# A change to a kernel

A Trainium2 kernel in Tile for eight cores. Each change is traced through the code before it is run; then its result is given, and at the end why.

## The inputs

From the reference program:

~~~python
kernel_name = 'mk_cond_resid_d2_seqx_r2_10ffca'
_drawn_inputs = setup_float32
def setup_float32(seed: int=0):
    np.random.seed(seed)
    _w = jnp.asarray
    def _rec_inputs():
        import jax
        import jax.numpy as jnp
        _rk = jax.random.key(0)
        x = -7.109e-05 + 0.9999 * jax.random.normal(jax.random.fold_in(_rk, 1), (8, 1024, 512), jnp.float32)
        _lenS = 1024 - jax.random.randint(jax.random.fold_in(_rk, 7), (8,), 0, max(1, 1024 // 4) + 1, jnp.int32)
        _lenS2 = 1024 - jax.random.randint(jax.random.fold_in(_rk, 8), (8,), 0, max(1, 1024 // 4) + 1, jnp.int32)
        cond_1024 = -0.00356592 + 0.997978 * jax.random.normal(jax.random.fold_in(_rk, 11), (8, 512), jnp.float32)
        return (x, cond_1024)
    x, cond_1024 = _rec_inputs()
    def _L0_cond_setup():
        import jax, jax.numpy as jnp
        import numpy as np
        import math
        N, T, D, H = (128, 256, 512, 512)
        key = jax.random.key(0)
        k1, k2, k3, k4 = jax.random.split(key, 4)
        x = jax.random.normal(k1, (N, T, D), dtype=jnp.float32)
        h0 = jax.random.normal(k2, (N, H), dtype=jnp.float32)
        Wx = jax.random.normal(k3, (D, H), dtype=jnp.float32) / math.sqrt(D)
        Wh = jax.random.normal(k4, (H, H), dtype=jnp.float32) / math.sqrt(H)
        b = jnp.zeros((H,), dtype=jnp.float32)
        return {'x': x, 'h0': h0, 'Wx': Wx, 'Wh': Wh, 'b': b}
    _L0_cond_all = _L0_cond_setup()
    _L0_cond_in = {k: v for k, v in _L0_cond_all.items() if k in ('Wx', 'Wh', 'b')}
    del _L0_cond_all
    def _L1_cond_setup():
        import jax, jax.numpy as jnp
        import numpy as np
        N, T, D, H = (128, 256, 512, 512)
        key = jax.random.key(0)
        k1, k2, k3, k4 = jax.random.split(key, 4)
        x = jax.random.normal(k1, (N, T, D), dtype=jnp.float32)
        h0 = jax.random.normal(k2, (N, H), dtype=jnp.float32)
        Wx = jax.random.normal(k3, (D, H), dtype=jnp.float32) / np.sqrt(D)
        Wh = jax.random.normal(k4, (H, H), dtype=jnp.float32) / np.sqrt(H)
        b = jnp.zeros((H,), dtype=jnp.float32)
        return {'x': x, 'h0': h0, 'Wx': Wx, 'Wh': Wh, 'b': b}
    _L1_cond_all = _L1_cond_setup()
    _L1_cond_in = {k: v for k, v in _L1_cond_all.items() if k in ('Wx', 'Wh', 'b')}
    del _L1_cond_all
    return {'x': x, 'cond_1024': cond_1024, 'L0_cond_Wx': _L0_cond_in['Wx'], 'L0_cond_Wh': _L0_cond_in['Wh'], 'L0_cond_b': _L0_cond_in['b'], 'L1_cond_Wx': _L1_cond_in['Wx'], 'L1_cond_Wh': _L1_cond_in['Wh'], 'L1_cond_b': _L1_cond_in['b']}
def setup_float32(seed=0):
    import zlib
    import numpy as np
    out = dict(_drawn_inputs(seed))
    spreads = {'L0_cond_b': (0.0, 0.1), 'L1_cond_b': (0.0, 0.1)}
    factors = {}
    for name, (base, spread) in spreads.items():
        noise = np.random.default_rng([zlib.crc32(name.encode()), seed]).standard_normal(out[name].shape)
        drawn = base * np.exp(spread * noise) if base else spread * noise
        out[name] = jnp.asarray(drawn.astype(out[name].dtype))
    for name, factor in factors.items():
        out[name] = (out[name] * factor).astype(out[name].dtype)
    return out
def setup_inputs():
    return {k: jnp.asarray(v).astype(jnp.bfloat16) for k, v in setup_float32(0).items()}
~~~

## The kernel

This version passes the check below.

~~~python
import concourse.bass as bass
import concourse.tile as tile
from concourse import mybir
from concourse.libnrt import PhysicalAddress, get_dma_mask_from_physical, logical_to_physical_core_id
from concourse.masks import make_identity
BF = mybir.dt.bfloat16
F32 = mybir.dt.float32
AF = mybir.ActivationFunctionType
ALU = mybir.AluOpType
ET = mybir.EngineType
T = 1024
D = 512
K = 4
L = 22
C = (T + L - 1) // L
NP = L // 2
CL = T - (C - 1) * L
WARM = (14, 13)
WARMUPS = 6
TOL = D * 2.0 ** -16
def input_shard_spec():
    return {
        "x": (("core_a", "core_b", "hbm"), None, None),
        "cond_1024": (("core_a", "core_b", "hbm"), None),
    }
def cols(j):
    return C if j < CL else C - 1
def kernel(tc, ins, outs):
    nc = tc.nc
    x = ins["x"][0]
    out = outs[0][:, :, :]
    import contextlib
    st = contextlib.ExitStack()
    with st:
        pool = st.enter_context(tc.sbuf_pool(name="sb", bufs=1))
        wpool = st.enter_context(tc.sbuf_pool(name="warm", bufs=2))
        ps_chain = st.enter_context(tc.psum_pool(name="psc", bufs=1))
        ps_xw = st.enter_context(tc.psum_pool(name="psx", bufs=2))
        ps_tr = st.enter_context(tc.psum_pool(name="pst", bufs=2))
        rows = pool.tile([2 * C, NP, D], BF, name="rows")
        xs = [rows[:, i] for i in range(NP)]
        rows1 = pool.tile([C, NP, D], BF, name="rows1")
        own = [(rows[0:C] if j % 2 == 0 else rows1[:])[:, j // 2] for j in range(L)]
        wx = [pool.tile([128, K, D], BF, name=f"wx{l}") for l in range(2)]
        wh = [pool.tile([128, K, D], BF, name=f"wh{l}") for l in range(2)]
        bT = [pool.tile([128, K], BF, name=f"b{l}") for l in range(2)]
        h0T = pool.tile([128, K], BF, name="h0T")
        def load_x(engs, i, m=1):
            n = cols(2 * i)
            for jj in range(2):
                src = bass.AP(x.tensor, x.offset + (2 * i + jj) * D, [[L * D, n], [2 * D, m], [1, D]])
                engs[jj].dma_start(out=rows[jj * C:jj * C + n, i:i + m], in_=src)
        def load_w(eng, t, name, ks=range(K)):
            src = ins[name].rearrange("(k p) h -> p k h", p=128)
            ks = list(ks)
            eng.dma_start(out=t[:, ks[0]:ks[-1] + 1], in_=src[:, ks[0]:ks[-1] + 1])
        seq = [L - WARM[0] + s for s in range(WARM[0])] + list(range(L - WARM[0]))
        pairs = []
        for j in seq:
            if j // 2 not in pairs:
                pairs.append(j // 2)
        warmer = pool.tile([128, 512], BF, name="warmer")
        ident = pool.tile([128, 128], BF, name="ident")
        ones = pool.tile([128, 128], BF, name="ones")
        nc.vector.memset(warmer[:], 0.0)
        nc.vector.memset(rows[:, CL // 2:NP], 0.0)
        nc.vector.memset(ones[:], 1.0)
        make_identity(nc, ident[:])
        load_x([nc.sync, nc.scalar], pairs[0])
        load_w(nc.sync, wx[0], "L0_cond_Wx")
        load_x([nc.sync, nc.scalar], pairs[1])
        load_w(nc.scalar, wh[0], "L0_cond_Wh")
        with nc.allow_non_contiguous_dma(reason="bias columns"):
            nc.gpsimd.dma_start(out=bT[0][:], in_=ins["L0_cond_b"].rearrange("(k p) -> p k", p=128))
            nc.gpsimd.dma_start(out=h0T[:], in_=ins["cond_1024"][0].rearrange("(k p) -> p k", p=128))
            nc.gpsimd.dma_start(out=bT[1][:], in_=ins["L1_cond_b"].rearrange("(k p) -> p k", p=128))
        for i, m in ((6, 1), (7, 1), (8, 3), (0, 4)):
            load_x([nc.sync, nc.sync], i, m)
        load_w(nc.sync, wx[1], "L1_cond_Wx")
        load_w(nc.sync, wh[1], "L1_cond_Wh")
        xT = [pool.tile([128, K, 2, C], BF, name=f"xT{i}") for i in range(NP)]
        x2T = [pool.tile([128, K, 2, C], BF, name=f"x2T{i}") for i in range(NP)]
        xw = [[pool.tile([128, K, C], F32, name=f"xw{l}_{j}") for j in range(L)] for l in range(2)]
        hT = [[pool.tile([128, K, 2, C], BF, name=f"hT{l}_{i}") for i in range(NP)] for l in range(2)]
        wend = [pool.tile([128, K, C], BF, name=f"wend{l}") for l in range(2)]
        okl = pool.tile([128, 2], F32, name="okl")
        ok_mine = pool.tile([128, 1], F32, name="ok_mine")
        ok_all = pool.tile([128, 8, 1], F32, name="ok_all")
        ok_i = pool.tile([128, 1], mybir.dt.int32, name="ok_i")
        big = pool.tile([2 * C, 7, NP, D], BF, name="big")
        chain = [[ps_chain.tile([128, K, 128], F32, name=f"ch{l}{q}")[:, :, 0:C] for q in range(2)] for l in range(2)]
        def busy(n):
            for _ in range(n):
                pw = ps_xw.tile([128, 512], F32, name="pw", tag="pxw")
                nc.tensor.matmul(pw[:], lhsT=warmer[:, :128], rhs=warmer[:], start=True, stop=True)
        pts = {}
        def transposes(i, half):
            if half == 0:
                pts[i] = ps_tr.tile([128, K, 2 * C], BF, name="ptr", tag="pt")
            pt = pts[i]
            for m in (2 * half, 2 * half + 1):
                nc.tensor.transpose(pt[:, m, :], xs[i][:, m * 128:(m + 1) * 128], ident[0:2 * C, 0:2 * C])
            if half == 1:
                nc.vector.tensor_copy(xT[i][:].rearrange("p k j c -> p k (j c)"), pt[:])
        def xw_unit(l, j, direct=None):
            src = (xT if l == 0 else x2T)[j // 2]
            p = ps_xw.tile([128, K, 128], F32, name="pxw", tag="pxw")
            for m in range(K):
                for k in range(K):
                    nc.tensor.matmul(p[:, m, 0:C], lhsT=wx[l][:, k, m * 128:(m + 1) * 128],
                                     rhs=src[:, k, j % 2], start=(k == 0), stop=(k == K - 1))
            if direct is not None:
                nc.vector.tensor_tensor(out=chain[l][direct % 2][:, :, 1:C], in0=p[:, :, 0:C - 1],
                                        in1=bT[l][:].unsqueeze(2).to_broadcast([128, K, C - 1]), op=ALU.add)
            nc.vector.tensor_tensor(out=xw[l][j][:], in0=p[:, :, 0:C],
                                    in1=bT[l][:].unsqueeze(2).to_broadcast([128, K, C]), op=ALU.add)
        def add_out(j):
            i, jj = j // 2, j % 2
            nc.vector.tensor_tensor(out=x2T[i][:, :, jj], in0=x2T[i][:, :, jj], in1=hT[1][i][:, :, jj], op=ALU.add)
        def evac_out(j, p):
            h = D // 2
            nc.vector.tensor_copy(own[j][:, 0:h], p[:, 0:h])
            nc.scalar.activation(own[j][:, h:D], p[:, h:D], AF.Copy)
        def out_rows_unit(j):
            p = ps_tr.tile([128, D], BF, name="pout", tag="pt")[0:C]
            for m in range(K):
                nc.tensor.transpose(p[:, m * 128:(m + 1) * 128], x2T[j // 2][:, m, j % 2], ident[:])
            evac_out(j, p)
        def out_first():
            p = ps_tr.tile([128, D], F32, name="pfirst", tag="pt")[0:C]
            for t, start in ((x2T, True), (hT[1], False)):
                for m in range(K):
                    nc.tensor.matmul(p[:, m * 128:(m + 1) * 128], lhsT=t[0][:, m, 0], rhs=ident[:],
                                     start=start and m == 0, stop=not start and m == K - 1, skip_group_check=True)
            evac_out(0, p)
        state = {}
        def seed(l, s):
            W = WARM[l]
            q = s % 2
            if s < W:
                j = L - W + s
                nc.vector.tensor_copy(chain[l][q][:, :, 1:C], xw[l][j][:, :, 0:C - 1])
            else:
                nc.vector.tensor_copy(chain[l][q], xw[l][s - W][:])
        def step(l, s):
            W = WARM[l]
            q = s % 2
            warm = s < W
            lo = 1 if warm else 0
            if warm:
                dst = wend[l] if s == W - 1 else wpool.tile([128, K, C], BF, name=f"hw{l}", tag=f"hw{l}")
                dap = dst[:, :, lo:C]
                nxt = lambda k, a: dst[:, k, a:C]
            else:
                j = s - W
                dst = hT[l][j // 2]
                dap = dst[:, :, j % 2, :]
                nxt = lambda k, a: dst[:, k, j % 2, a:C]
            if s == 0:
                nc.scalar.activation(dap, xw[l][L - W][:, :, 0:C - 1], AF.Tanh)
            else:
                prev = state[l]
                for m in range(K):
                    for k in range(K):
                        nc.tensor.matmul(chain[l][q][:, m, lo:C], lhsT=wh[l][:, k, m * 128:(m + 1) * 128],
                                         rhs=prev(k, lo), start=False, stop=(k == K - 1), skip_group_check=True)
                nc.scalar.activation(dap, chain[l][q][:, :, lo:C], AF.Tanh)
            state[l] = nxt
        def check_layer(l):
            d = pool.tile([128, K, C - 1], F32, name=f"d{l}")
            d2 = pool.tile([128, K, C - 1], BF, name=f"dd{l}")
            eng = nc.gpsimd if l == 0 else nc.vector
            eng.tensor_tensor(out=d[:], in0=hT[l][NP - 1][:, :, 1, 0:C - 1], in1=wend[l][:, :, 1:C], op=ALU.subtract)
            eng.tensor_tensor(out=d2[:], in0=d[:], in1=d[:], op=ALU.mult)
            p = ps_tr.tile([128, C - 1], F32, name="pchk", tag="pt")
            for k in range(K):
                nc.tensor.matmul(p[:], lhsT=ones[:], rhs=d2[:, k], start=(k == 0), stop=(k == K - 1))
            le = pool.tile([128, C - 1], F32, name=f"le{l}")
            nc.vector.tensor_scalar(le[:], p[:], TOL, None, op0=ALU.is_le)
            nc.vector.tensor_reduce(out=okl[:, l:l + 1], in_=le[:], axis=mybir.AxisListType.X, op=ALU.min)
        def pos(l, s):
            return L - WARM[l] + s if s < WARM[l] else s - WARM[l]
        def add_x2(j):
            i, jj = j // 2, j % 2
            nc.vector.tensor_tensor(out=x2T[i][:, :, jj], in0=xT[i][:, :, jj], in1=hT[0][i][:, :, jj], op=ALU.add)
        S1, S2 = WARM[0] + L, WARM[1] + L
        first2 = L - WARM[1]
        with tc.manual_schedule(engines={ET.PE, ET.Activation, ET.DVE}):
            busy(WARMUPS)
            transposes(pairs[0], 0)
            transposes(pairs[0], 1)
            for l in range(2):
                for q in range(2):
                    nc.tensor.matmul(chain[l][q], lhsT=warmer[:, :128], start=True, stop=True, skip_group_check=True,
                                     rhs=warmer[:, :K * C].rearrange("p (a b) -> p a b", a=K))
            busy(1)
            xw_unit(0, seq[0])
            step(0, 0)
            transposes(pairs[1], 0)
            transposes(pairs[1], 1)
            xw_unit(0, seq[1], direct=1)
            xw_unit(0, seq[2], direct=2)
            s2 = 0
            backlog = 0
            for s in range(1, S1):
                j = s - WARM[0]
                step(0, s)
                if s == 1:
                    transposes(pairs[2], 0)
                    transposes(pairs[2], 1)
                if s + 2 < L:
                    xw_unit(0, seq[s + 2])
                if j - 1 >= first2:
                    xw_unit(1, j - 1)
                elif s + 2 >= L:
                    xw_unit(1, backlog)
                    backlog += 1
                if j >= 0:
                    add_x2(j)
                if j - 1 > first2:
                    seed(1, j - 1 - first2)
                if s + 2 < S1:
                    seed(0, s + 2)
                if s == 2:
                    transposes(pairs[3], 0)
                    transposes(pairs[3], 1)
                elif s > 2 and (s + 5) // 2 < NP:
                    transposes(pairs[(s + 5) // 2], 1 - s % 2)
                if s == 4:
                    for l in range(2):
                        nc.vector.tensor_copy(wend[l][:, :, 0:1], h0T[:].unsqueeze(2))
                if j - 2 >= first2:
                    step(1, s2)
                    s2 += 1
            xw_unit(1, L - 1)
            step(1, s2)
            seed(1, s2 + 1)
            seed(1, s2 + 2)
            xw_unit(1, backlog)
            backlog += 1
            check_layer(0)
            for s in range(s2 + 1, S2):
                j = s - WARM[1]
                step(1, s)
                if j == 0:
                    out_first()
                elif j >= 2:
                    out_rows_unit(j - 1)
                if backlog < first2 and (j < 0 or j >= 4):
                    xw_unit(1, backlog)
                    backlog += 1
                if j >= 1:
                    add_out(j)
                if s + 2 < S2:
                    seed(1, s + 2)
            out_rows_unit(L - 1)
            check_layer(1)
            nc.vector.tensor_tensor(out=ok_mine[:], in0=okl[:, 0:1], in1=okl[:, 1:2], op=ALU.min)
        def out_rows(j, r):
            return bass.AP(out.tensor, out.offset + (r[0] * T + j) * D, [[L * D, cols(j)], [T * D, len(r)], [1, D]])
        def out_own(i, m, jj):
            return bass.AP(out.tensor, out.offset + (2 * i + jj) * D, [[L * D, cols(2 * i)], [2 * D, m], [1, D]])
        with tc.collective(replica_groups=[list(range(8))], shared_outs=[big[:], ok_all[:]], sems=L + 1) as cc:
            for arm in tc.SwitchCoreId([ET.Pool, ET.SP], n=512):
                rank = arm.logical % 8
                if rank == 0:
                    cc.wait_entry_barrier(synchronizes=[big[:]])
                    inc = 0
                    for r in range(1, 8):
                        src = logical_to_physical_core_id(arm.logical + r, arm.node_id_4)
                        mask = get_dma_mask_from_physical(src, arm.pa.phys)
                        inc += bin(mask).count("1")
                    def send_own(i0, m, jj):
                        n = cols(2 * i0)
                        nc.sync.dma_start(out=out_own(i0, m, jj), in_=(rows1 if jj else rows)[0:n, i0:i0 + m])
                    groups = {5: (1, 2), 11: (3, 3), 15: (6, 2), 19: (8, 2)}
                    for j in range(L):
                        if j < 2 or j >= L - 2:
                            send_own(j // 2, 1, j % 2)
                        p0 = (j % 2) * C
                        src = big[p0:p0 + C, :, j // 2, :]
                        cc.wait_inc(cc.sems[j], inc, acquire=[src])
                        nc.sync.dma_start(out=out_rows(j, range(1, 8)), in_=src[0:cols(j)])
                        if j in groups:
                            for jj in range(2):
                                send_own(*groups[j], jj)
                else:
                    dst = logical_to_physical_core_id(arm.logical - rank, arm.node_id_4)
                    pa = PhysicalAddress.from_phys(dst, arm.node_id_4)
                    mask = get_dma_mask_from_physical(arm.pa.phys, dst)
                    for j in range(L):
                        p0 = (j % 2) * C
                        cc.remote_dma(big[p0:p0 + C, rank - 1, j // 2, :], own[j], remote_sem=cc.sems[j], pid=pa.pnc,
                                      routing_id=pa.rid, dma_engine_mask=mask)
            inc = cc.remote_dma_broadcast_einops(ok_all[:], ok_mine[:], remote_sem=cc.sems[L], repeat="R p f -> S p R f")
            cc.wait_inc(cc.sems[L], inc, acquire=[ok_all[:]])
        okm = pool.tile([128, 1], F32, name="okm")
        nc.vector.tensor_reduce(out=okm[:], in_=ok_all[:, :, 0], axis=mybir.AxisListType.X, op=ALU.min)
        nc.vector.tensor_copy(ok_i[:], okm[:])
        ok = nc.values_load(ok_i[0:1, 0:1], min_val=0, max_val=1)
        with tc.If(ok == 0):
            hb = [pool.tile([128, K], BF, name=f"hb{n}") for n in range(2)]
            pre = pool.tile([128, K], F32, name="pre")
            fb = big[0:C, 0, 0:8, :]
            for l in range(2):
                if l == 1:
                    for j in range(L):
                        add_x2(j)
                        xw_unit(1, j)
                nc.vector.tensor_copy(hb[0][:], h0T[:])
                with tc.For_i(0, C, 1) as c:
                    for j in range(L):
                        p = ps_tr.tile([128, K], F32, name="pseq", tag="pt")
                        for m in range(K):
                            for k in range(K):
                                nc.tensor.matmul(p[:, m:m + 1], lhsT=wh[l][:, k, m * 128:(m + 1) * 128],
                                                 rhs=hb[j % 2][:, k:k + 1], start=(k == 0), stop=(k == K - 1))
                        nc.vector.tensor_tensor(out=pre[:].unsqueeze(2), in0=p[:].unsqueeze(2),
                                                in1=xw[l][j][:, :, bass.ds(c, 1)], op=ALU.add)
                        nc.scalar.activation(hb[1 - j % 2][:], pre[:], AF.Tanh)
                        nc.vector.tensor_copy(hT[l][j // 2][:, :, j % 2, bass.ds(c, 1)], hb[1 - j % 2][:].unsqueeze(2))
            for j in range(L):
                add_out(j)
                out_rows_unit(j)
                with tc.collective(replica_groups=[list(range(8))], shared_outs=[fb], sems=1) as cf:
                    inc = cf.remote_dma_broadcast_einops(fb, own[j], remote_sem=cf.sems[0], repeat="R p f -> S p R f")
                    cf.wait_inc(cf.sems[0], inc, acquire=[fb])
                nc.sync.dma_start(out=out_rows(j, range(8)), in_=fb[0:cols(j)])
~~~

## The check

Each version is built for the chip and then run in the instruction-level simulator with its race detector on. The run must end, and the outputs must be finite and agree with the reference within bounds. A version can fail by a data race, a semaphore race, a deadlock, NaN or inf, wrong values, a read of memory that it has not written, or a refusal by the build. The simulator fills memory that was never written with NaN and refuses most reads of bytes that still belong to an earlier tile. Tile gives a tile its slot at its first write; tiles of one tag take their slots in the order in which the code first writes them, while other ready work may be reordered; a deadlock over slots is found when the kernel is built. The race detector takes semaphore waits and drains, with what follows from them, as order. Queue order serves between TensorE's matmuls and transposes, except in the row-tile case below; on another engine it does not order a compute instruction's write after an earlier compute instruction's read, whatever the distance. It also counts as data races, when nothing orders them, two engines on one PSUM bank and 32-partition quadrant, reads included; two matmuls from different row tiles of one tiling mode into one bank and quadrant; and two Pool instructions in which different Q7 cores both read or both write the same 16 partitions, the cores being counted from each operand's start partition. A wait on an engine's compute instruction covers its earlier compute instructions. Most reads of SBUF or PSUM bytes last written under another tensor's name are refused, padding included.

## Change 1, to the kernel above

~~~diff
--- before.py
+++ after.py
@@ -63,21 +63,23 @@
         ident = pool.tile([128, 128], BF, name="ident")
         ones = pool.tile([128, 128], BF, name="ones")
         nc.vector.memset(warmer[:], 0.0)
-        nc.vector.memset(rows[:, CL // 2:NP], 0.0)
+        for i in [p for p in pairs if cols(2 * p) < C]:
+            nc.vector.memset(rows[:, i], 0.0)
         nc.vector.memset(ones[:], 1.0)
         make_identity(nc, ident[:])
-        load_x([nc.sync, nc.scalar], pairs[0])
-        load_w(nc.sync, wx[0], "L0_cond_Wx")
-        load_x([nc.sync, nc.scalar], pairs[1])
-        load_w(nc.scalar, wh[0], "L0_cond_Wh")
+        with tc.manual_schedule(engines={ET.SP, ET.Activation}):
+            load_x([nc.sync, nc.scalar], pairs[0])
+            load_w(nc.sync, wx[0], "L0_cond_Wx")
+            load_x([nc.sync, nc.scalar], pairs[1])
+            load_w(nc.scalar, wh[0], "L0_cond_Wh")
+            for i, m in ((6, 1), (7, 1), (8, 3), (0, 4)):
+                load_x([nc.sync, nc.sync], i, m)
+            load_w(nc.sync, wx[1], "L1_cond_Wx")
+            load_w(nc.sync, wh[1], "L1_cond_Wh")
         with nc.allow_non_contiguous_dma(reason="bias columns"):
             nc.gpsimd.dma_start(out=bT[0][:], in_=ins["L0_cond_b"].rearrange("(k p) -> p k", p=128))
             nc.gpsimd.dma_start(out=h0T[:], in_=ins["cond_1024"][0].rearrange("(k p) -> p k", p=128))
             nc.gpsimd.dma_start(out=bT[1][:], in_=ins["L1_cond_b"].rearrange("(k p) -> p k", p=128))
-        for i, m in ((6, 1), (7, 1), (8, 3), (0, 4)):
-            load_x([nc.sync, nc.sync], i, m)
-        load_w(nc.sync, wx[1], "L1_cond_Wx")
-        load_w(nc.sync, wh[1], "L1_cond_Wh")
         xT = [pool.tile([128, K, 2, C], BF, name=f"xT{i}") for i in range(NP)]
         x2T = [pool.tile([128, K, 2, C], BF, name=f"x2T{i}") for i in range(NP)]
         xw = [[pool.tile([128, K, C], F32, name=f"xw{l}_{j}") for j in range(L)] for l in range(2)]
@@ -117,22 +119,18 @@
         def add_out(j):
             i, jj = j // 2, j % 2
             nc.vector.tensor_tensor(out=x2T[i][:, :, jj], in0=x2T[i][:, :, jj], in1=hT[1][i][:, :, jj], op=ALU.add)
-        def evac_out(j, p):
-            h = D // 2
-            nc.vector.tensor_copy(own[j][:, 0:h], p[:, 0:h])
-            nc.scalar.activation(own[j][:, h:D], p[:, h:D], AF.Copy)
         def out_rows_unit(j):
             p = ps_tr.tile([128, D], BF, name="pout", tag="pt")[0:C]
             for m in range(K):
                 nc.tensor.transpose(p[:, m * 128:(m + 1) * 128], x2T[j // 2][:, m, j % 2], ident[:])
-            evac_out(j, p)
+            nc.vector.tensor_copy(own[j], p)
         def out_first():
             p = ps_tr.tile([128, D], F32, name="pfirst", tag="pt")[0:C]
             for t, start in ((x2T, True), (hT[1], False)):
                 for m in range(K):
                     nc.tensor.matmul(p[:, m * 128:(m + 1) * 128], lhsT=t[0][:, m, 0], rhs=ident[:],
                                      start=start and m == 0, stop=not start and m == K - 1, skip_group_check=True)
-            evac_out(0, p)
+            nc.vector.tensor_copy(own[0], p)
         state = {}
         def seed(l, s):
             W = WARM[l]
@@ -205,11 +203,11 @@
             for s in range(1, S1):
                 j = s - WARM[0]
                 step(0, s)
+                if s + 2 < L:
+                    xw_unit(0, seq[s + 2])
                 if s == 1:
                     transposes(pairs[2], 0)
                     transposes(pairs[2], 1)
-                if s + 2 < L:
-                    xw_unit(0, seq[s + 2])
                 if j - 1 >= first2:
                     xw_unit(1, j - 1)
                 elif s + 2 >= L:
@@ -246,13 +244,13 @@
                     out_first()
                 elif j >= 2:
                     out_rows_unit(j - 1)
-                if backlog < first2 and (j < 0 or j >= 4):
-                    xw_unit(1, backlog)
-                    backlog += 1
                 if j >= 1:
                     add_out(j)
                 if s + 2 < S2:
                     seed(1, s + 2)
+                if backlog < first2 and (j < 0 or j >= 4):
+                    xw_unit(1, backlog)
+                    backlog += 1
             out_rows_unit(L - 1)
             check_layer(1)
             nc.vector.tensor_tensor(out=ok_mine[:], in0=okl[:, 0:1], in1=okl[:, 1:2], op=ALU.min)
~~~

### Trace

Step 1. The diff, in order.
- Memset: one memset over `rows[:, CL // 2:NP]` becomes a memset per pair index with `cols(2 * p) < C`. It touches `rows`.
- Loads: the `x` and weight loads go under `tc.manual_schedule(engines={ET.SP, ET.Activation})`, ahead of the three Pool DMAs. They touch `rows`, `wx`, `wh`.
- `evac_out` is removed; `out_rows_unit` and `out_first` each use one vector copy from tag `pt` into `own[j]`.
- Main loop: `xw_unit(0, seq[s + 2])` moves ahead of the `s == 1` transposes. Tags `pxw` and `pt`, buffers `xT`, `xw[0]`.
- Tail loop: the backlog `xw_unit(1, backlog)` moves behind `add_out(j)` and `seed(1, s + 2)`. Tag `pxw`, buffers `x2T`, `xw[1]`, `chain[1]`.

Step 2. Constants. `C = (1024 + 21) // 22 = 47`, `CL = 1024 - 46*22 = 12`, `NP = 11`. `WARM = (14, 13)`, so `S1 = 36`, `S2 = 35`, `first2 = 9`. `seq` is 8..21 then 0..7, and `pairs` is 4,5,6,7,8,9,10,0,1,2,3.

Step 3. Does the memset still cover the same bytes? `cols(2 * p) < C` holds when 2p >= 12, thus p = 6..10. The old slice was `rows[:, 6:11]`. The union is equal. The short loads fill 46 of 47 rows in each half for these pairs, so row 46 and row 93 are zeros from the memsets, which are still written before the loads in the code. Pairs 0..5 load all 47 rows per half. Covered.

Step 4. Does the load order leave some tile unloaded? Pairs 4 and 5, then 6, 7, 8..10, 0..3 make all eleven. `wx[0]`, `wh[0]`, `wx[1]`, `wh[1]` are all still loaded, and `bT`, `h0T` still come from Pool. For their data the SP and Activation loads wait at most on DVE memsets, and those wait on no load. No cycle starts here; the block closes before the PE/Activation/DVE block opens.

Step 5. Is the single copy legal? `nc.vector.tensor_copy(own[j], p)`: `p` is `[0:C]` of a `[128, D]` PSUM tile, 47 by 512; `own[j]` is 47 by 512 in `rows` or `rows1`, both starting at partition 0. VectorE reads bf16 or fp32 from PSUM and writes bf16 to SBUF; the PSUM page of the Trainium skill restricts narrow writes into PSUM, not reads out of it. All 512 columns are written, as the two halves did together. With ScalarE gone from that bank, there is one reader fewer, and the later `send_own` and `remote_dma` have one producer. The rows of `rows` overwritten here were read by transposes long before, a dependency that Tile tracks. Nothing wrong with it.

Step 6. Main loop: does an `xw_unit` now run before its `xT`? At s = 1, `seq[3] = 11`, pair 5 = `pairs[1]`, transposed before the loop. At s = 2, `seq[4] = 12`, pair 6 = `pairs[2]`, transposed late in trip s = 1, still earlier. At s = 3, `seq[5] = 13`, pair 6. At s = 4, `seq[6] = 14`, pair 7 = `pairs[3]`, made at s = 2. At s = 6, `seq[8] = 16`, pair 8 = `pairs[4]`, halves at s = 3 and s = 4. At s = 19, `seq[21] = 7`, pair 3 = `pairs[10]`, halves at s = 15 and s = 16. Every source exists first. The two tags live in separate pools, so the swap puts no slot wait between them.

Step 7. Tail loop: does every `seed` still find its `xw[1]`? First the backlog count. In the main loop the `elif s + 2 >= L` branch is taken for s >= 20 while j - 1 < 9, with j = s - 14: s = 20, 21, 22, 23, giving units 0, 1, 2, 3. From s = 24 (j = 10), `xw_unit(1, j - 1)` makes 9 up to 20 at s = 35. After the loop come unit 21 and then `xw_unit(1, backlog)` = unit 4, so `backlog = 5`.

`step(1, s2)` runs in the main loop for j = 11..21, so `s2 = 11` at its end; then step 11, `seed(1, 12)` and `seed(1, 13)`, the latter reading `xw[1][0]`. The tail runs s = 12..34, with j = s - 13 = -1..21.

Step 8. Trips of the tail. For s + 2 >= 13, `seed(1, s + 2)` executes `nc.vector.tensor_copy(chain[l][q], xw[l][s - W][:])`, reading `xw[1][j + 2]`.
- j = -1: seed reads `xw[1][1]`, then unit 5 is made; `backlog = 6`.
- j = 0, 1, 2, 3: `(j < 0 or j >= 4)` is false, no unit; seeds read `xw[1][2]`, `[3]`, `[4]`, `[5]`. All written.
- j = 4 (s = 17): the seed for step 19 reads `xw[1][6]`. `backlog` is 6, so units 0..5 and 9..21 exist and unit 6 does not. Only after the seed does `xw_unit(1, backlog)` write `xw[1][6]`.
- j = 5: the seed reads `xw[1][7]` ahead of unit 7. j = 6: `xw[1][8]` ahead of unit 8.
- j = 7: reads `xw[1][9]`, written long before. The last seed, j = 19, reads `xw[1][21]`, written.

In the previous order, unit 6 was made in the trip j = 4 just before its seed, with exactly zero trips of slack. The move spends slack that did not exist.

Step 9. Could another line write `xw[1][6]` earlier? The tile is `pool.tile([128, K, C], F32, name=f"xw{l}_{j}")`, own name, one buffer. Its writers are `xw_unit(1, 6)` here and in the fallback inside `tc.If(ok == 0)`, later still. No memset covers it. Could the scheduler bring the write forward? The copy is traced before the write, so the write is a write after read behind it, and DVE order is fixed by `manual_schedule`. The read comes first on every schedule.

Step 10. Does moving the unit behind `add_out` corrupt its input? At j = 4 `add_out(4)` changes `x2T[2]` half 0 while unit 6 reads `x2T[3]` half 0; at j = 5 and 6, halves 5 and 6 change and units 7 and 8 are read. No overlap.

Step 11. Weighing. The loads, memsets, copies and main-loop swap hold. The tail move makes three seeds read `xw[1][6]`, `[7]`, `[8]` before any write of those tiles. The first is at s = 17, certain on every schedule, and NaN downstream would only follow from it. The forecast is a refused read of unwritten memory; a builder refusal of a tile read without a first write is the lesser possibility.

Verdict before the run: it reads memory that it has not written, or goes out of bounds (chance of passing: 3 in 100).

### Result

The version read memory that it had not written, or went out of bounds.

~~~text
concourse.bass_interp.WorkerFailure: Worker process crashed during simulation: 1 (exit code 1), 2 (exit code 1), 3 (exit code 1), 4 (exit code 1), 5 (exit code 1), 6 (exit code 1), 7 (exit code 1), 8 (exit code 1)
Worker 1 raised RuntimeError: Attempt to read data for sbuf tensor xw1_6_204 (id: 68) accessed memory that's uninitialized
(The other workers' errors are in this exception's `raised`, and on stderr.)
~~~

## Trying a fix

Step 8 found this: xw1_6 in the message is `xw[1][6]`, read by `seed(1, s + 2)` at j = 4, s = 17, ahead of unit 6. Units 6, 7 and 8 must each be made one trip earlier; starting at j = 3 supplies that and keeps the moved block behind the seed.

~~~diff
--- before.py
+++ after.py
@@ -249,5 +249,5 @@
                 if s + 2 < S2:
                     seed(1, s + 2)
-                if backlog < first2 and (j < 0 or j >= 4):
+                if backlog < first2 and (j < 0 or j >= 3):
                     xw_unit(1, backlog)
                     backlog += 1
~~~

Units 6, 7 and 8 now come at j = 3, 4 and 5, and their seeds at j = 4, 5 and 6. Each unit still reads its x2T half before `add_out(6)`, `add_out(7)` and `add_out(8)` change it. The number of units stays nine, no tile is added, and tag pxw is still evacuated in order by DVE. The remaining risk is a fault in the tail or in the sends, which the stopped run did not reach; it looks small. Chance of passing: 92 in 100.

The patched version passed the check.

The run confirms that every tail seed now finds its `xw[1]` tile and that no second fault follows in the simulator; the patched version was not run on a chip. It cures the fault and adds no wait. The moved block stays behind the seed, but its last three units come at j = 3, 4 and 5. "must each be made one trip earlier" is too strong: the same trip, ahead of the seed, also serves. The other hunks were not run alone.

## Why change 1 failed

The deciding rule is the check's: a VectorE copy's read of memory that the kernel has not written is refused. What protected these lines before the change was their order within a trip, with `xw_unit(1, backlog)` ahead of `seed(1, s + 2)`.

A chip would be harmed too: the SBUF read would seed the recurrence with whatever bytes are there. Whether `check_layer(1)` would notice and trigger the fallback was not run.

The trace in hindsight. The forecast of the change was right, and step 8 decided it. The first result settles step 11's alternative: the simulator, not the builder, refused the read. The patched version keeps every hunk of the change and passes, so nothing in the runs contradicts steps 3 to 6, which cleared the other edits. Step 10's argument on `x2T` also holds one trip earlier, because units 6, 7 and 8 still read their halves before `add_out` changes them.

To carry over. When a producer call is moved behind a consumer in the same loop trip, tabulate by trip which item the consumer reads and which items exist by then, including the trips in which a condition skips the producer.
